# A change to a kernel

A Trainium2 kernel in raw Bass. Each change is traced through the code before it is run; then its result is given, and at the end why.

## The inputs

From the reference program:

~~~python
kernel_name = 'mk_xattn_ffn_d2_seqx_r8_b34d01'
~~~

The reference program's inputs, by name, type and shape:

~~~text
x: float32 [2, 512, 128]
ctx_1024: float32 [2, 77, 128]
L0_xattn_conv_w: float32 [4, 128, 128]
L0_xattn_conv_b: float32 [128]
L0_ffn_router_w: float32 [8, 128]
L0_ffn_router_b: float32 [8]
L0_ffn_W: float32 [8, 128, 256]
L0_ffn_V: float32 [8, 128, 256]
L0_ffn_W_out: float32 [8, 256, 128]
L1_xattn_Wq: float32 [128, 128]
L1_xattn_bq: float32 [128]
L1_xattn_Wk: float32 [128, 128]
L1_xattn_bk: float32 [128]
L1_xattn_Wv: float32 [128, 128]
L1_xattn_bv: float32 [128]
L1_xattn_Wo: float32 [128, 128]
L1_xattn_bo: float32 [128]
L1_ffn_router_w: float32 [160, 128]
L1_ffn_expert_bias: float32 [160]
L1_ffn_w_gate: float32 [160, 64, 128]
L1_ffn_w_down: float32 [160, 128, 64]
L1_ffn_w_gate_shared: float32 [64, 128]
L1_ffn_w_down_shared: float32 [128, 64]
~~~

## The kernel

This version passes the check below. Parts that the changes do not touch are left out, as marked.

~~~python
import concourse.bass as bass
from concourse import mybir
from contextlib import ExitStack
F32 = mybir.dt.float32
F32R = mybir.dt.float32r
BF16 = mybir.dt.bfloat16
ALU = mybir.AluOpType
ACT = mybir.ActivationFunctionType
AX = mybir.AxisListType
P = 128
B, T, C = 2, 512, 77
NT = B * T // P
HALF = 512
EPS = 1e-5
UNITS, RATE = 256, 4
NCONV = (C - RATE) // RATE + 1
CONV_ROWS = NCONV * RATE
E0, HID0, CAPACITY = 8, 256, 256
H, D = 16, 8
GROUPS, HG = 4, 4
STACK = 3 * HG * D
SCALE = D ** -0.5
E1, INTER, TOP, ROUTED_SCALE = 160, 64, 8, 2.5
UNITS0 = 2 * E0
NWAIT0, NH0 = 4, 4
# ... lines 26 to 32 stand in the diff
SELS = EC // 2
BLOCK = E1 // KT
KE = E1 - BLOCK
# ... lines 36 to 53 left out
NSPLIT = _at
# ... lines 55 to 57 left out
RB0, BV, BO, EB = 0, E0, E0 + P, E0 + 2 * P
NROWS = E0 + 2 * P + E1
def build_program(nc, x, ctx, conv_w, conv_b, split_in, consts_in, rows_in, bqk_in, w0_in, sel0_in, w1_in, sel1_in, gate_dram,
                  out):
    stack = ExitStack()
    with stack:
        def sb(name, shape, dt=F32):
            return stack.enter_context(nc.sbuf_tensor(name, shape, dt))
        def sem(name):
            return stack.enter_context(nc.semaphore(name))
        resid = sb("resid", [P, NT, P])
# ... lines 69 to 80 left out
        par_hi = sb("par_hi", [P, NSPLIT], F32R)
# ... lines 82 to 84 left out
        rows = sb("rows", [P, NROWS])
# ... lines 86 to 101 left out
        NE = 8
        gate1 = sb("gate1", [P, 4, NT, E1])
# ... lines 104 to 116 left out
        k3 = sb("k3", [STACK, GROUPS, B, C])
        k3_part = sb("k3_part", [STACK, GROUPS, B, C], F32R)
        stacks = sb("stacks", [P, GROUPS * NT * P + B * H * C], F32R)
        q_stack = stacks[:, 0:GROUPS * NT * P].rearrange("p (g t) -> p g t", g=GROUPS)
        k_stack = stacks[:, GROUPS * NT * P:GROUPS * NT * P + B * H * C].rearrange("p (b h c) -> p b h c", b=B, h=H)
# ... lines 122 to 130 stand in the diff
        prob_parts1 = turned[:, :].bitcast(BF16)[:, 0:3 * NT * BLOCK]\
            .rearrange("p (n g j e) -> p n g j e", n=NT, j=3, e=EC)
        spread = (turned[:, :], more_room[:, :], gate1[:, 2:4, :, :].rearrange("p a n e -> p (a n e)")[:, 0:4 * HALF])
        oT = sb("oT", [P, NT * P])
# ... lines 135 to 154 left out
        waiting0 = [gated[:, :, :].rearrange(flat3), oT[:, :], silu_more[:, 0, :], silu_more[:, 1, :]]
# ... lines 156 to 162 left out
        q_full = (gated[:, 0, :], gated[:, 1, :], hw[:, 0, :], hw[:, 1, :])
        yT = shifted[:, 0:NT, :].rearrange("p n d -> p (n d)")
        xT = yT
        psum = stack.enter_context(nc.psum_tensor("psum", [P, 8, HALF], F32))
        bank = [psum[:, i, :] for i in range(8)]
        acc = bank[6:8]
        def hi(name, a=0, b=None):
            s, e = SPLIT[name]
            return par_hi[:, s + a:(e if b is None else s + b)]
        def lo(name, a=0, b=None):
            s, e = SPLIT[name]
            return par_lo[:, s + a:(e if b is None else s + b)]
        def full(name):
            return par[:, slice(*SPLIT[name])]
# ... lines 177 to 183 stand in the diff
        conv_loaded = sem("conv_loaded")
        par_loaded = sem("par_loaded")
        par_late_loaded = sem("par_late_loaded")
        const_loaded = sem("const_loaded")
        rows_loaded = sem("rows_loaded")
# ... lines 189 to 192 left out
        dve_step = sem("dve_step")
        pool_step = sem("pool_step")
        var_ready = sem("var_ready")
        std_ready = sem("std_ready")
        xn_ready = sem("xn_ready")
# ... lines 198 to 212 left out
        v_psum = sem("v_psum")
# ... lines 214 to 217 left out
        v_ready = sem("v_ready")
        q_psum = sem("q_psum")
        q_hi_ready = sem("q_hi_ready")
        q_lo_ready = sem("q_lo_ready")
        q1_psum = sem("q1_psum")
        q1_hi_ready = sem("q1_hi_ready")
# ... lines 224 to 229 stand in the diff
        q_max_ready = [sem(f"q_max_ready{b}") for b in range(B)]
        scoresT_ready = sem("scoresT_ready")
        exp_done = sem("exp_done")
# ... lines 233 to 238 left out
        proj_done = sem("proj_done")
# ... lines 240 to 279 left out
        y_psum = sem("y_psum")
# ... lines 281 to 291 left out
        l0_silu = sem("l0_silu")
# ... lines 293 to 297 left out
        def unit0(u):
            if u < UNITS0 - 4:
                return divmod(u, 2)
            half, e = divmod(u - (UNITS0 - 4), 2)
            return E0 - 2 + e, half
        def by_part(a):
            return a.rearrange("p (i q) -> p i q", i=2)
# ... lines 305 to 315 stand in the diff
            return a[:, t0:t1, 0:BLOCK].rearrange("p n (g e) -> p n g e", e=EC)
        def period_gates(w):
            r, half, _ = pairs_of(w)
# ... lines 319 to 331 left out
        def load_shifted(eng, b):
# ... lines 333 to 337 left out
            for i, (dst, t, p0, p1, row) in enumerate(pieces):
                if i == 2:
                    eng.wait_ge(rows_zeroed, 2)
                eng.dma_start(dst[p0:p1, t, :], x[b, row:row + p1 - p0, :]).then_inc(shift_loaded, 16)
        block = stack.enter_context(nc.Block())
        @block.sync
        def _(sp):
# ... lines 345 to 348 left out
            sp.wait_ge(zeroed, 1)
            for b in range(B):
                sp.dma_start(addend[UNITS - NCONV - P:P, b * (NT // B) + 1, :],
                             conv_b.unsqueeze(0).broadcast_to([NCONV, P])).then_inc(add_loaded, 16)
                sp.dma_start(addend[T - C - 3 * P:P, b * (NT // B) + 3, :], ctx[b, :, :]).then_inc(add_loaded, 16)
# ... lines 354 to 366 left out
            def spread_gates(r, half):
# ... lines 368 to 376 left out
                for i in range(2):
                    src = rows_of[r % KT - 1, r // KT, i, :, half * HALF:(half + 1) * HALF]
                    sp.dma_start(spread[slot][i * INTER:(i + 1) * INTER, :].rearrange("p (g t) -> p g t", g=ROW_GROUPS),
                                 src.unsqueeze(0).broadcast_to([INTER, ROW_GROUPS, HALF])).then_inc(l1_spread[slot], 16)
# ... lines 381 to 394 left out
            for i, (t0, t1) in enumerate(((0, NT // 2), (NT // 2, NT // 2 + 2), (NT // 2 + 2, NT))):
                sp.wait_ge(out_ready, i + 1)
                sp.dma_start(out.rearrange("b t d -> (b t) d").rearrange("(n p) d -> p n d", p=P)[:, t0:t1, :],
                             resid[:, t0:t1, :]).then_inc(stored, 16)
            sp.wait_ge(stored, 48)
        @block.gpsimd
        def _(pool):
            steps = [0]
            def step(ins):
                steps[0] += 1
                ins.then_inc(pool_step, 1)
                pool.wait_ge(pool_step, steps[0])
            pool.memset(shifted[:, 0:NT, :].rearrange("p (n two) d -> p n two d", two=2)[:, :, 1, :], 0.0)\
                .then_inc(rows_zeroed, 1)
# ... lines 409 to 416 stand in the diff
                    .then_inc(par_lo_ready, 1)
            pool.wait_ge(par_loaded, 16)
# ... lines 419 to 421 left out
            pool.tensor_copy(ident_bf[:, :], ident).then_inc(ident_cast, 1)
            pool.tensor_copy(tri_bf[:, :], const[:, TRI:TRI + E0 * E0]).then_inc(ident_cast, 1)
            def split_part(high, low, full, width, done, count):
                pool.tensor_tensor(high, full, const[:, ONES:ONES + 1].broadcast_to([P, width]), ALU.mult)\
                    .then_inc(done, 1)
                pool.wait_ge(done, count + 1)
                pool.tensor_tensor(low, full, high.bitcast(F32), ALU.subtract).then_inc(done, 1)
                pool.wait_ge(done, count + 2)
            def split0_up(r):
                up = slice(0, 2 * HID0)
                pool.wait_ge(l0_loaded[r % 2], 16 * (r // 2 + 1))
                wait(pool, l0_a, 2 * (r - 1))
                split_part(w_hi[r % 2][:, up], w_lo[r % 2][:, up], raw[r % 2][:, up], 2 * HID0, l0_up_split, 2 * r)
            def split0_down(r):
                down = slice(2 * HID0, 3 * HID0)
                wait(pool, l0_down, 2 * (r - 1))
                split_part(w_hi[r % 2][:, down], w_lo[r % 2][:, down], raw[r % 2][:, down], HID0, l0_down_split, 2 * r)
            def split1(r):
                pool.wait_ge(l1_loaded[r % 2], 16 * (r // 2 + 1))
                if r == 0:
                    pool.wait_ge(l0_down, UNITS0)
# ... lines 443 to 449 left out
            def low_weights1(r):
# ... lines 451 to 454 left out
                pool.tensor_tensor(down_lo[r % NDOWN], raw[r % 2][:, HALF:2 * HALF], down_hi[r % NDOWN].bitcast(F32),
                                   ALU.subtract).then_inc(l1_down_split, 2)
            def keys_low():
                low = slice(2 * HG * D, STACK)
                pool.wait_ge(k3_ready, 2 * GROUPS)
                pool.tensor_tensor(k3_part[low, :, :, :], k3[low, :, :, :], k3_part[low, :, :, :].bitcast(F32),
                                   ALU.subtract).then_inc(k3_parted, 1)
# ... lines 462 to 467 left out
            def queries1_low():
                mid = slice(HG * D, 2 * HG * D)
                for g in range(GROUPS):
                    pool.wait_ge(q1_hi_ready, g + 1)
                    pool.wait_ge(q1_full_ready, g + 1)
                    dst = q_stack[mid, g, T:2 * T]
                    pool.tensor_tensor(dst, q_full[g][mid, :], dst.bitcast(F32), ALU.subtract).then_inc(q1_lo_ready, 1)
            def rows_low():
                for half in range(2):
                    cols = slice(half * HALF, (half + 1) * HALF)
# ... lines 478 to 480 left out
            def gate_rests():
                def rest(k):
                    t0, t1 = GATE_SETS[k]
                    pool.wait_ge(prob_hi_ready, k + 1)
                    pool.tensor_tensor(by_cell(rest1, t0, t1), by_cell(prob1, t0, t1), prob_parts1[:, t0:t1, :, 0, :],
                                       ALU.subtract).then_inc(rest_ready, 1)
                def low(k):
# ... lines 488 to 490 left out
                    pool.tensor_tensor(prob_parts1[:, t0:t1, :, 2, :], by_cell(rest1, t0, t1),
                                       prob_parts1[:, t0:t1, :, 1, :], ALU.subtract).then_inc(prob_low_ready, 1)
                last = len(GATE_SETS) - 1
                rest(0)
                for k in range(1, last + 1):
# ... lines 496 to 521 stand in the diff
            for r in range(2, NUP):
                split1(r)
# ... lines 524 to 528 left out
        def _(act):
            def ln_std(n, t0, t1):
                act.wait_ge(var_ready, n)
# ... lines 532 to 534 left out
            def high_half(n, half):
                act.wait_ge(xT_psum, 2 * (n - 1) + half + 1)
                act.activation(xT_hi[:, half * HALF:(half + 1) * HALF], bank[half], ACT.Copy).then_inc(xT_hi_ready, 1)
            def full_then_high(n, count):
                act.wait_ge(xT_psum, 2 * n - 1)
                act.activation(xT[:, 0:HALF], bank[0], ACT.Copy).then_inc(xT_ready[0], 1)
                for half in range(2):
                    act.wait_ge(xT_ready[half], count)
# ... lines 543 to 547 left out
            act.dma_start(bqk[:, :], bqk_in).then_inc(rows_loaded, 16)
            act.dma_start(rows[:, :], rows_in.broadcast_to([P, NROWS])).then_inc(rows_loaded, 16)
# ... lines 550 to 554 left out
            act.activation(par_hi[:, 0:NEARLY], par[:, 0:NEARLY], ACT.Copy).then_inc(par_hi_ready, 1)
# ... lines 556 to 560 left out
            act.wait_ge(rows_loaded, 32)
            act.activation(ones_row[:, :], const[0:1, ONES:ONES + P], ACT.Copy).then_inc(eb_hi_ready, 1)
            act.activation(eb_hi[:, :], rows[0:1, EB:EB + E1], ACT.Copy).then_inc(eb_hi_ready, 1)
            act.wait_ge(par_late_loaded, 16)
            act.activation(par_hi[:, NEARLY:NSPLIT], par[:, NEARLY:NSPLIT], ACT.Copy).then_inc(par_hi_ready, 1)
            for g in range(GROUPS):
                act.wait_ge(k_psum, g // 2 * 2 + 2)
                for part, dst in ((slice(0, STACK), k3_part), (slice(2 * HG * D, STACK), k3)):
                    act.activation(dst[part, g, :, :], bank[2 + g // 2][part, (g % 2) * B * C:(g % 2 + 1) * B * C]
                                   .rearrange("p (b c) -> p b c", b=B),
                                   ACT.Identity, bias=bqk[part, GROUPS + g:GROUPS + g + 1]).then_inc(k3_ready, 1)
# ... lines 572 to 574 left out
            def silu0(u):
                act.wait_ge(l0_b, u + 1)
                wait(act, l0_gated, u - 1)
                act.activation(by_part(silu0_out[u % 2]), psum[:, 2:4, :], ACT.Silu).then_inc(l0_silu, 1)
            def high0(v):
                act.wait_ge(l0_hw, v + 1)
                wait(act, l0_down, v + 1 - NH0)
                act.activation(h0_hi[v % NH0], weighed0[v % 2], ACT.Copy).then_inc(l0_hi, 1)
            def stack_head(h):
                act.wait_ge(k3_parted, 1)
                act.activation(k_stack[0:STACK, :, h, :], k3_part[:, h // HG, :, :].bitcast(F32), ACT.Copy,
                               scale=const[0:STACK, HMASK + h % HG:HMASK + h % HG + 1]).then_inc(k_stack_ready, 1)
# ... lines 587 to 598 left out
            act.wait_ge(l0_down, UNITS0 - 2)
# ... lines 600 to 603 left out
            for part in range(2):
                cols = slice(part * HALF, (part + 1) * HALF)
                act.wait_ge(l0_hw, v + part + 1)
                act.activation(h0_hi[v % NH0][:, cols], weighed0[v % 2][:, cols], ACT.Copy).then_inc(l0_hi, 1)
            high_half(2, 0)
            act.wait_ge(l0_down, UNITS0)
            act.activation(yT[:, HALF:2 * HALF], acc[1], ACT.Copy).then_inc(yT_ready[1], 1)
            for g in range(GROUPS):
                act.wait_ge(q_psum, g + 1)
                act.activation(q_stack[0:STACK, g, 0:T], bank[2 + g][0:STACK, :], ACT.Identity,
                               bias=bqk[:, g:g + 1]).then_inc(q_hi_ready, 1)
            def head_exp(i):
                act.wait_ge(scoresT_ready, i + 1)
                wait(act, pv_done, i // HG - 1)
                act.activation(exps[:, i % NE, :], bank[head_bank(i)][0:C, :], ACT.Exp, scale=SCALE).then_inc(exp_done, 1)
# ... lines 619 to 664 stand in the diff
            act.activation(oT[:, T:2 * T], bank[1], ACT.Copy).then_inc(oT_ready[1], 1)
            for half in range(2):
# ... lines 667 to 745 left out
        def _(dve):
            steps = [0]
            def step(ins):
                steps[0] += 1
                ins.then_inc(dve_step, 1)
                dve.wait_ge(dve_step, steps[0])
# ... lines 752 to 766 left out
            def statistics_half(half):
                statistics(resid, range(half * NT // 2, (half + 1) * NT // 2)).then_inc(var_ready, 1)
# ... lines 769 to 771 left out
            def low_half(n, half):
                cols = slice(half * HALF, (half + 1) * HALF)
# ... lines 774 to 776 left out
            def conv_operand():
                dve.wait_ge(convT_psum, 1)
                dve.wait_ge(zeroed, 2)
                at = UNITS - NCONV - P
# ... lines 781 to 804 left out
            for half in range(2):
                cols = slice(half * HALF, (half + 1) * HALF)
# ... lines 807 to 810 left out
            dve.wait_ge(rows_loaded, 32)
# ... lines 812 to 815 left out
            def gate0(u, part=slice(0, 2)):
                n, cols = part.stop - part.start, slice(part.start * HALF, part.stop * HALF)
                dve.wait_ge(l0_silu, u + 1)
                dve.wait_ge(l0_a, u + 1)
                dve.tensor_tensor(waiting0[u % NWAIT0][:, cols].rearrange("p (i q) -> p i q", i=n),
                                  silu0_out[u % 2][:, cols].rearrange("p (i q) -> p i q", i=n), psum[:, part, :], ALU.mult)\
                    .then_inc(l0_gated, 1)
            def weigh0(v, part=slice(0, 2)):
                n, cols = part.stop - part.start, slice(part.start * HALF, part.stop * HALF)
                dve.wait_ge(l0_gated, v + part.stop if v == UNITS0 - 1 else v + 1)
                dve.wait_ge(l0_gates, v + 1)
                wait(dve, l0_hi, v - 1)
                wait(dve, l0_lo, v - 1)
                dve.tensor_tensor(weighed0[v % 2][:, cols].rearrange("p (i q) -> p i q", i=n),
                                  waiting0[v % NWAIT0][:, cols].rearrange("p (i q) -> p i q", i=n),
                                  bank[4 + v % 2].unsqueeze(1).broadcast_to([P, n, HALF]), ALU.mult).then_inc(l0_hw, 1)
            def low0(v, part=slice(0, 2)):
                cols = slice(part.start * HALF, part.stop * HALF)
                dve.wait_ge(l0_hi, v + part.start + 1)
                dve.tensor_tensor(h0_lo[v % NH0][:, cols], weighed0[v % 2][:, cols], h0_hi[v % NH0][:, cols].bitcast(F32),
                                  ALU.subtract).then_inc(l0_lo, 1)
# ... lines 837 to 842 left out
            step(dve.tensor_tensor(pair_eq[:, :, :, :].rearrange(flat), pair_eq[:, :, :, :].rearrange(flat),
                                   tri_bf[:, :].unsqueeze(1).broadcast_to([P, NT, E0 * E0]), ALU.mult))
            step(dve.tensor_tensor(pair_gt[:, :, :, :], pair_gt[:, :, :, :], pair_eq[:, :, :, :], ALU.add))
            step(dve.tensor_reduce(rank0[:, :, :], pair_gt[:, :, :, :], AX.X, ALU.add))
            dve.tensor_scalar(chosen0[:, :, :], rank0[:, :, :], 2.0, None, ALU.is_lt).then_inc(chosen_ready, 1)
            dve.tensor_scalar(second0[:, :, :], rank0[:, :, :], 1.0, None, ALU.is_equal)
            dve.tensor_scalar(first0[:, :, :], rank0[:, :, :], 0.0, None, ALU.is_equal)
            step(dve.tensor_reduce(top0[:, 0, :], lg0[:, :, :], AX.X, ALU.max))
# ... lines 851 to 863 stand in the diff
            dve.tensor_tensor(first0[:, :, :], first0[:, :, :],
# ... lines 865 to 871 stand in the diff
                                          float(CAPACITY), comb0[:, :, :], ALU.is_lt, ALU.mult))
            rest = tmp0[:, :, :]
            step(dve.tensor_copy(parts0[:, :, 0, :], comb0[:, :, :]))
# ... lines 875 to 880 stand in the diff
            gate0(2)
            for u in range(FIRST_WEIGHED, UNITS0 - 1):
                for i, v in enumerate(WEIGH0[u]):
                    weigh0(v)
                    if i == 0:
                        gate0(u)
                    low0(v)
            u = UNITS0 - 1
            parts = (slice(0, 1), slice(1, 2))
            weigh0(u - 1)
            for part in parts:
                gate0(u, part)
            low0(u - 1)
# ... lines 894 to 900 stand in the diff
                weigh0(u, part)
            normalise_half(2, 0)
            for part in parts:
                low0(u, part)
            low_half(2, 0)
            def query_low(g):
                mid = slice(HG * D, 2 * HG * D)
                dve.wait_ge(q_hi_ready, g + 1)
# ... lines 909 to 935 stand in the diff
                dve.wait_ge(pv_turned, n + 1)
                pv = bank[0].rearrange("p (t h d) -> p t h d", t=NT // B, h=HG)
                step(dve.reciprocal(inv[:, n % 2, :, :], pv[:, :, :, D]))
                dve.tensor_tensor(onat[:, t0:t0 + NT // B, g * HG * D:(g + 1) * HG * D].rearrange("p t (h d) -> p t h d", h=HG),
                                  pv[:, :, :, 0:D],
                                  inv[:, n % 2, :, :].unsqueeze(3).broadcast_to([P, NT // B, HG, D]), ALU.mult)\
                    .then_inc(onat_ready, 1)
            def copy_group(n):
# ... lines 944 to 994 stand in the diff
            dve.tensor_copy(xT[:, HALF:2 * HALF], bank[1]).then_inc(xT_ready[1], 1)
            def choose(k):
# ... lines 997 to 1011 left out
            def keep_chosen(k):
# ... lines 1013 to 1015 left out
                dve.tensor_tensor(parts1[:, t0:t1, :, 0:3 * EC].rearrange("p n c (j e) -> p (n c) j e", e=EC),
                                  prob_parts1[:, t0:t1, :, :, :].rearrange("p n g j e -> p (n g) j e"),
                                  mask1[:, t0:t1, :].rearrange("p n (g e) -> p (n g) e", e=EC).unsqueeze(2)
                                  .broadcast_to(shape), ALU.mult).then_inc(parts1_ready, 1)
# ... lines 1020 to 1033 left out
            def add_shared():
                dve.wait_ge(shared_down, 1)
                for half in range(2):
                    part = resid[:, half * NT // 2:(half + 1) * NT // 2, :]
# ... lines 1038 to 1083 left out
            dve.wait_ge(y_psum, 3)
            outputs(0, NT // 2, 0)
            dve.wait_ge(half_done, 2)
            for i in range(2):
                cols = slice(i * 2 * P, (i + 1) * 2 * P)
                dve.tensor_copy(yT[:, HALF:2 * HALF][:, cols], acc[1][:, cols]).then_inc(last_yT_ready, 1)
# ... lines 1090 to 1093 left out
        def _(pe):
            mm = nc.tensor.matmul
            def three(dst, w, rhs, start, stop):
                (wh, wl), (rh, rl) = w, rhs
# ... lines 1098 to 1106 stand in the diff
            def transpose_rows(before, t0=0, t1=NT):
                for t in range(t0, t1):
                    pe.wait_ge(xn_ready, before + t + 1)
                    last = nc.tensor.transpose(bank[t // 4][:, (t % 4) * P:(t % 4 + 1) * P], xn[:, t, :], ident)
                    if t % 4 == 3:
                        last.then_inc(xT_psum, 1)
            pe.wait_ge(const_loaded, 16)
            for b in range(B):
                pe.wait_ge(xn_ready, b + 1)
# ... lines 1116 to 1126 left out
            for g in range(GROUPS):
                c = (g * STACK, (g + 1) * STACK)
                three(bank[2 + g // 2][0:STACK, (g % 2) * B * C:(g % 2 + 1) * B * C],
                      (hi("wk", *c), lo("wk", *c)), (hi("ctxT"), lo("ctxT")), True, True).then_inc(k_psum, 1)
# ... lines 1131 to 1134 left out
            last.then_inc(v_psum, 1)
# ... lines 1136 to 1164 left out
            def b0(u):
# ... lines 1166 to 1168 left out
                wait(pe, l0_silu, u)
                ups0(u, HID0, 2, l0_b)
            def a0(u):
                pe.wait_ge(xT_lo_ready, 2)
                wait(pe, l0_gated, u)
                ups0(u, 0, 0, l0_a)
            def gates0(v):
                e, half = unit0(v)
                pe.wait_ge(l0_sel_loaded[e % 2], 16 * (e // 2 + 1))
                if v == 0:
                    pe.wait_ge(combT0_ready, 1)
                    pe.wait_ge(v_ready, B)
                wait(pe, l0_hw, v - 1)
                mm(bank[4 + v % 2], sel[e % 2][0:3 * E0, :], combT0[:, half * HALF:(half + 1) * HALF], start=True, stop=True)\
                    .then_inc(l0_gates, 1)
            def down0(v):
                e, half = unit0(v)
                pe.wait_ge(l0_down_split, 2 * e + 2)
                for part in range(2):
                    pe.wait_ge(l0_lo, v + 1 + (part if v == UNITS0 - 1 else 0))
# ... lines 1189 to 1194 left out
            def transpose_back(n, t0=0, t1=NT):
                for t in range(t0, t1):
# ... lines 1197 to 1199 left out
                    if t % 4 == 3:
                        last.then_inc(y_psum, 1)
            pe.wait_ge(k3_ready, 2 * GROUPS)
# ... lines 1203 to 1210 left out
            for u in range(FIRST_WEIGHED, UNITS0):
                for v in WEIGH0.get(u, (UNITS0 - 2, UNITS0 - 1)):
                    gates0(v)
                b0(u)
                a0(u)
                for v in WEIGH0.get(u - 1, ()):
                    down0(v)
# ... lines 1218 to 1227 stand in the diff
                c = (g * STACK, (g + 1) * STACK)
                pe.wait_ge(xT_lo_ready, 3)
                three(bank[2 + g][0:STACK, :], (hi("wq", *c), lo("wq", *c)), cols(0), True, True).then_inc(q_psum, 1)
            transpose_back(0, NT // 2, NT)
# ... lines 1232 to 1273 stand in the diff
                              exps[:, (n * HG + j) % NE, :], start=True, stop=True)
                last.then_inc(pv_done, 1)
            def turn_group(n):
                pe.wait_ge(pv_copied, n + 1)
                pe.wait_ge(q_max_ready[0], GROUPS)
                wait(pe, onat_ready, n)
                for t in range(NT // B):
                    last = nc.tensor.transpose(bank[0][:, t * P:(t + 1) * P], pv_sb[:, n % 2, t * P:(t + 1) * P], ident)
# ... lines 1282 to 1377 stand in the diff
                    pe.wait_ge(xT_ready[t // 4], 2)
                    last = mm(bank[logits_bank(k)][:, (t - t0) * E1:(t - t0 + 1) * E1], xT[:, t * P:(t + 1) * P], full("rw1"),
                              start=False, stop=t == t1 - 1)
                last.then_inc(logits1, 1)
            for half in range(2):
                mm(acc[half], full("wgs"), xT[:, half * HALF:(half + 1) * HALF], start=True, stop=True)\
# ... lines 1384 to 1408 left out
            def up1(h):
# ... lines 1410 to 1416 left out
                three(bank[i], (up_hi[r % NUP][:, c], up_lo[r % NUP][:, c]), cols(half), True, True).then_inc(l1_up, 1)
            def gates1(w):
                r, half, _ = pairs_of(w)
# ... lines 1420 to 1546 left out
~~~

## The check

Each version is built for the chip and then run in the instruction-level simulator with its race detector on. The run must end, and the outputs must be finite and agree with the reference within bounds. A version can fail by a data race, a semaphore race, a deadlock, NaN or inf, wrong values, a read of memory that it has not written, or a refusal by the build. The simulator fills memory that was never written with NaN and refuses most reads of bytes that still belong to an earlier tile. The race detector takes semaphore waits and drains, with what follows from them, as order. Queue order serves between TensorE's matmuls and transposes, except in the row-tile case below; on another engine it does not order a compute instruction's write after an earlier compute instruction's read, whatever the distance. It also counts as data races, when nothing orders them, two engines on one PSUM bank and 32-partition quadrant, reads included; two matmuls from different row tiles of one tiling mode into one bank and quadrant; and two Pool instructions in which different Q7 cores both read or both write the same 16 partitions, the cores being counted from each operand's start partition. A wait on an engine's compute instruction covers its earlier compute instructions. Most reads of SBUF or PSUM bytes last written under another tensor's name are refused, padding included.

## Change 1, to the kernel above

~~~diff
--- before.py
+++ after.py
@@ -26,7 +26,7 @@
 FIRST_WEIGHED = 3
 WEIGH0 = {3: (0,), 4: (1,), 5: (2,), 6: (3, 4), 7: (5,), 8: (6, 7), 9: (8,), 10: (9,), 11: (10,), 12: (11,), 13: (12,),
           14: (13,)}
-FIRST_KEYS, KEYS_EACH = 4, 2
+FIRST_KEYS, KEYS_EACH = 6, 2
 CELL = 32
 ROW_GROUPS, KT = 4, 4
 EC = E1 // (ROW_GROUPS * KT)
@@ -122,9 +122,8 @@
         values_room = sb("values_room", [P, B * H * CELL])
         v_ones = values_room[0:C, :].rearrange("p (b h c) -> p b h c", b=B, h=H)
         nmax = sb("nmax", [P, NT, H])
+        nmax_pad = sb("nmax_pad", [P, 2, P])
         exps = gate1[0:C, :, :, :].rearrange("p a n e -> p (a n e)")[:, 0:NE * HALF].rearrange("p (i q) -> p i q", i=NE)
-        nmax_pad = gate1[:, :, :, :].rearrange("p a n e -> p (a n e)")[:, NE * HALF:NE * HALF + 2 * 4 * P]\
-            .rearrange("p (i t c) -> p i t c", i=2, t=NT // B)
         pv_sb = turned[:, 0:2 * HALF].rearrange("p (i q) -> p i q", i=2)
         inv = sb("inv", [P, 2, NT // B, HG])
         onat = turned[:, 2 * HALF:4 * HALF].rearrange("p (n d) -> p n d", d=P)
@@ -177,7 +176,6 @@
         ident = const[:, IDENT:IDENT + P]
         rows_zeroed = sem("rows_zeroed")
         zeroed = sem("zeroed")
-        pads_zeroed = sem("pads_zeroed")
         x_loaded = sem("x_loaded")
         shift_loaded = sem("shift_loaded")
         add_loaded = sem("add_loaded")
@@ -224,6 +222,8 @@
         q1_full_ready = sem("q1_full_ready")
         q1_lo_ready = sem("q1_lo_ready")
         scores_ready = sem("scores_ready")
+        halves_added = sem("halves_added")
+        bias_added = sem("bias_added")
         max_taken = sem("max_taken")
         nmax_ready = sem("nmax_ready")
         nmaxT_psum = sem("nmaxT_psum")
@@ -305,11 +305,15 @@
         def wait(eng, s, value):
             if value > 0:
                 eng.wait_ge(s, value)
-        STEPS, TILES = B * GROUPS, NT // B
         def head_bank(i):
             return (2, 3, 5)[i % 3]
         def values_bank(n):
-            return 4 if n < STEPS - 1 else 5
+            return 4 if n < B * GROUPS - 1 else 5
+        def scores_part(n):
+            if n < NT:
+                return n // 2, n % 2 * 2, 2, 2 + n % 2 * 2
+            t, g = divmod(n - NT, GROUPS)
+            return NT // B + t, g, 1, 6 + n % 2
         def logits_bank(k):
             return 2 + k
         def by_cell(a, t0, t1):
@@ -409,8 +413,9 @@
             pool.memset(shifted[:, NT:NT + B, :], 0.0).then_inc(rows_zeroed, 1)
             pool.memset(addend[:, :, :], 0.0).then_inc(zeroed, 1)
             pool.memset(conv_x[:, :, :, :], 0.0).then_inc(zeroed, 1)
+            pool.memset(nmax_pad[:, :, :], 0.0).then_inc(zeroed, 1)
             pool.memset(v_ones[:, :, :, :], 0.0).then_inc(zeroed, 1)
-            pool.wait_ge(zeroed, 3)
+            pool.wait_ge(zeroed, 4)
             pool.memset(v_ones[:, :, :, D:D + 1], 1.0).then_inc(zeroed, 1)
             def par_low(c0, c1):
                 pool.tensor_tensor(par_lo[:, c0:c1], par[:, c0:c1], par_hi[:, c0:c1].bitcast(F32), ALU.subtract)\
@@ -496,26 +501,31 @@
                     rest(k)
                     low(k - 1)
                 low(last)
-            pool.memset(nmax_pad[:, :, :, :], 0.0).then_inc(pads_zeroed, 1)
+            pool.wait_ge(xn_ready, 2 * NT + B)
             split0_up(0)
-            pool.wait_ge(xn_ready, 2 * NT + B)
             split0_up(1)
             pool.wait_ge(chosen_ready, 1)
             split0_down(0)
             split0_down(1)
-            for r in range(2, E0):
+            split0_up(2)
+            for r in range(3, E0):
                 split0_up(r)
-                split0_down(r)
-                if r == 2:
+                if r == 3:
                     keys_low()
-                if r == 3:
+                if r == 4:
                     pool.wait_ge(par_hi_ready, 2)
                     par_low(NEARLY, NSPLIT)
                     pool.wait_ge(par_lo_ready, 2)
+                split0_down(r - 1)
+            split0_down(E0 - 1)
             bias_low()
             queries1_low()
             pool.wait_ge(q1_lo_ready, GROUPS)
-            pool.wait_ge(max_taken, B * GROUPS * (NT // B))
+            pool.wait_ge(halves_added, 2)
+            pool.tensor_tensor(resid[:, :, :], resid[:, :, :], rows[:, BO:BO + P].unsqueeze(1).broadcast_to([P, NT, P]),
+                               ALU.add).then_inc(bias_added, 1)
+            pool.wait_ge(bias_added, 1)
+            pool.wait_ge(max_taken, NT + NT // B * GROUPS)
             for r in range(2):
                 split1(r)
             pool.memset(parts1[:, :, :, :], 0.0).then_inc(parts1_zeroed, 1)
@@ -619,46 +629,38 @@
             def query1(g):
                 mid = slice(HG * D, 2 * HG * D)
                 act.wait_ge(q1_psum, g + 1)
-                act.activation(q_stack[0:STACK, g, T:2 * T], bank[1][0:STACK, :], ACT.Identity,
+                act.activation(q_stack[0:STACK, g, T:2 * T], bank[6 + g % 2][0:STACK, :], ACT.Identity,
                                bias=bqk[:, g:g + 1]).then_inc(q1_hi_ready, 1)
-                act.activation(q_full[g][mid, :], bank[1][mid, :], ACT.Identity,
+                act.activation(q_full[g][mid, :], bank[6 + g % 2][mid, :], ACT.Identity,
                                bias=bqk[mid, g:g + 1]).then_inc(q1_full_ready, 1)
             def maxima(g):
-                act.wait_ge(nmaxT_psum, g + 1)
+                act.wait_ge(nmaxT_psum, NT // B)
                 act.activation(q_stack[STACK:P, g, 0:T], bank[0][STACK:P, :], ACT.Copy).then_inc(q_max_ready[0], 1)
             def copy_group(n):
                 act.wait_ge(pv_done, n + 1)
                 wait(act, pv_turned, n - 1)
                 act.activation(pv_sb[:, n % 2, :], bank[values_bank(n)], ACT.Copy).then_inc(pv_copied, 1)
-            maxima(0)
             ln_std_half(2, 1)
             act.preload_act_table(ACT.Exp)
-            for i in range(0, 4):
+            high_half(2, 1)
+            for g in range(GROUPS):
+                query1(g)
+            maxima(0)
+            maxima(1)
+            head_exp(0)
+            maxima(2)
+            head_exp(1)
+            maxima(3)
+            for i in range(2, 7):
                 head_exp(i)
-            maxima(1)
-            high_half(2, 1)
-            for i in range(4, 7):
+            copy_group(0)
+            for i in range(7, 11):
                 head_exp(i)
-            query1(0)
-            head_exp(7)
-            copy_group(0)
-            maxima(2)
-            for i in range(8, 11):
+            copy_group(1)
+            for i in range(11, 14):
                 head_exp(i)
-            query1(1)
-            head_exp(11)
-            copy_group(1)
-            maxima(3)
-            for i in range(12, 15):
-                head_exp(i)
-            query1(2)
-            head_exp(15)
             copy_group(2)
-            query1(3)
-            for i in range(16, 21):
-                head_exp(i)
-            copy_group(3)
-            for i in range(21, B * H):
+            for i in range(14, B * H):
                 head_exp(i)
             act.preload_act_table(ACT.Sqrt)
             act.wait_ge(oT_psum, 2)
@@ -851,13 +853,7 @@
             step(dve.tensor_tensor(tmp0[:, :, :], lg0[:, :, :], second0[:, :, :], ALU.mult))
             step(dve.tensor_reduce(top0[:, 1, :], tmp0[:, :, :], AX.X, ALU.add))
             dve.tensor_tensor(top0[:, 2, :], top0[:, 1, :], top0[:, 0, :], ALU.subtract).then_inc(diff_ready, 1)
-            dve.wait_ge(v_psum, 1)
-            dve.wait_ge(zeroed, 4)
-            dve.wait_ge(rows_loaded, 32)
-            for b in range(B):
-                dve.tensor_tensor(v_ones[:, b, :, 0:D],
-                                  bank[4][0:C, b * P:(b + 1) * P].rearrange("p (h d) -> p h d", h=H),
-                                  rows[0:C, BV:BV + P].rearrange("p (h d) -> p h d", h=H), ALU.add).then_inc(v_ready, 1)
+            gate0(0)
             dve.wait_ge(tanh_ready, 1)
             dve.tensor_scalar(top0[:, 4, :], top0[:, 3, :], -0.5, 0.5, ALU.mult, ALU.add)
             step(dve.tensor_scalar(top0[:, 5, :], top0[:, 3, :], 0.5, 0.5, ALU.mult, ALU.add))
@@ -865,7 +861,6 @@
                               top0[:, 4, :].unsqueeze(2).broadcast_to([P, NT, E0]), ALU.mult)
             step(dve.tensor_tensor(second0[:, :, :], second0[:, :, :],
                                    top0[:, 5, :].unsqueeze(2).broadcast_to([P, NT, E0]), ALU.mult))
-            gate0(0)
             step(dve.tensor_tensor(comb0[:, :, :], first0[:, :, :], second0[:, :, :], ALU.add))
             dve.wait_ge(place_ready, 1)
             step(dve.scalar_tensor_tensor(comb0[:, :, :], bank[7][:, 0:NT * E0].rearrange("p (n e) -> p n e", n=NT),
@@ -875,6 +870,13 @@
             step(dve.tensor_tensor(rest, comb0[:, :, :], parts0[:, :, 0, :], ALU.subtract))
             step(dve.tensor_copy(parts0[:, :, 1, :], rest))
             dve.tensor_tensor(parts0[:, :, 2, :], rest, parts0[:, :, 1, :], ALU.subtract).then_inc(parts0_ready, 1)
+            dve.wait_ge(v_psum, 1)
+            dve.wait_ge(zeroed, 5)
+            dve.wait_ge(rows_loaded, 32)
+            for b in range(B):
+                dve.tensor_tensor(v_ones[:, b, :, 0:D],
+                                  bank[4][0:C, b * P:(b + 1) * P].rearrange("p (h d) -> p h d", h=H),
+                                  rows[0:C, BV:BV + P].rearrange("p (h d) -> p h d", h=H), ALU.add).then_inc(v_ready, 1)
             gate0(1)
             dve.wait_ge(combT0_psum, 1)
             dve.tensor_copy(combT0[:, :], bank[6].bitcast(BF16)[0:3 * E0, :]).then_inc(combT0_ready, 1)
@@ -894,7 +896,12 @@
             def add_half(half, at, ready, value):
                 part = resid[:, half * NT // 2:(half + 1) * NT // 2, :]
                 dve.wait_ge(ready, value)
-                step(dve.tensor_tensor(part, part, bank[at].rearrange("p (n d) -> p n d", d=P), ALU.add))
+                last = dve.tensor_tensor(part, part, bank[at].rearrange("p (n d) -> p n d", d=P), ALU.add)
+                if ready is y_psum:
+                    last.then_inc(halves_added, 1)
+                    dve.wait_ge(halves_added, value)
+                else:
+                    step(last)
             add_half(0, 0, y_psum, 1)
             statistics_half(0)
             for part in parts:
@@ -909,27 +916,23 @@
                 dst = q_stack[mid, g, 0:T]
                 dve.scalar_tensor_tensor(dst, bank[2 + g][mid, :], bqk[mid, g:g + 1], dst.bitcast(F32),
                                          ALU.add, ALU.subtract).then_inc(q_lo_ready, 1)
-            def take_max(k, t0, t1):
-                b, g = divmod(k, GROUPS)
-                for t in range(t0, t1):
-                    n = k * TILES + t
-                    dve.wait_ge(scores_ready, n + 1)
-                    dve.tensor_reduce(nmax[:, b * TILES + t, g * HG:(g + 1) * HG],
-                                      bank[6 + n % 2][:, 0:HG * C].rearrange("p (h c) -> p h c", h=HG),
-                                      AX.X, ALU.max, negate=True).then_inc(max_taken, 1)
-            def part_max(k):
-                b, g = divmod(k, GROUPS)
-                dve.wait_ge(max_taken, (k + 1) * TILES)
-                if k == 0:
-                    dve.wait_ge(pads_zeroed, 1)
-                wait(dve, nmaxT_psum, k - 1)
-                src = nmax[:, b * TILES:(b + 1) * TILES, g * HG:(g + 1) * HG]
-                dst, low = (nmax_pad[:, k % 2, :, STACK + i * H + g * HG:STACK + i * H + (g + 1) * HG] for i in range(2))
-                step(dve.tensor_copy(dst.bitcast(F32R), src))
-                dve.tensor_tensor(low.bitcast(F32R), src, dst, ALU.subtract).then_inc(nmax_ready, 1)
             def copy_max(g):
-                dve.wait_ge(nmaxT_psum, GROUPS + g + 1)
+                dve.wait_ge(nmaxT_psum, NT)
                 dve.tensor_copy(q_stack[STACK:P, g, T:2 * T], bank[1][STACK:P, :]).then_inc(q_max_ready[1], 1)
+            def take_max(n):
+                t, g, count, at = scores_part(n)
+                dve.wait_ge(scores_ready, n + 1)
+                dve.tensor_reduce(nmax[:, t, g * HG:(g + count) * HG].rearrange("p (k h) -> p k h", k=count),
+                                  psum[:, at:at + count, 0:HG * C].rearrange("p k (h c) -> p k h c", h=HG),
+                                  AX.X, ALU.max, negate=True).then_inc(max_taken, 1)
+                if g + count < GROUPS:
+                    return
+                dve.wait_ge(max_taken, n + 1)
+                wait(dve, nmaxT_psum, t - 1)
+                dst = nmax_pad[:, t % 2, STACK:STACK + H]
+                step(dve.tensor_copy(dst.bitcast(F32R), nmax[:, t, :]))
+                dve.tensor_tensor(nmax_pad[:, t % 2, STACK + H:P].bitcast(F32R), nmax[:, t, :], dst, ALU.subtract)\
+                    .then_inc(nmax_ready, 1)
             def normalise_group(n):
                 b, g = divmod(n, GROUPS)
                 t0 = b * (NT // B)
@@ -944,51 +947,48 @@
                 dve.wait_ge(pv_done, n + 1)
                 wait(dve, pv_turned, n - 1)
                 dve.tensor_copy(pv_sb[:, n % 2, :], bank[values_bank(n)]).then_inc(pv_copied, 1)
-            def whole_max(k):
-                take_max(k, 0, TILES)
-                part_max(k)
-            def max_and_copy(k):
-                take_max(k, 0, TILES // 2)
-                copy_max(k - 1 - GROUPS)
-                take_max(k, TILES // 2, TILES)
-                part_max(k)
             query_low(0)
             query_low(1)
             add_half(1, 1, y_psum, 2)
-            statistics_half(1)
-            whole_max(0)
             query_low(2)
             query_low(3)
-            whole_max(1)
+            statistics_half(1)
+            take_max(0)
+            take_max(1)
             normalise_half(2, 1)
+            take_max(2)
+            take_max(3)
             low_half(2, 1)
-            whole_max(2)
-            whole_max(3)
-            whole_max(4)
-            max_and_copy(5)
+            for n in range(4, NT):
+                take_max(n)
+            for n in range(NT, NT + 3 * GROUPS):
+                take_max(n)
             normalise_group(0)
-            max_and_copy(6)
+            for n in range(NT + 3 * GROUPS, NT + 4 * GROUPS):
+                take_max(n)
             normalise_group(1)
-            step(dve.tensor_tensor(resid[:, :, :], resid[:, :, :],
-                                   rows[:, BO:BO + P].unsqueeze(1).broadcast_to([P, NT, P]), ALU.add))
+            copy_max(0)
             normalise_group(2)
+            copy_max(1)
+            copy_max(2)
+            copy_group(3)
+            copy_max(3)
+            normalise_group(3)
             copy_group(4)
-            max_and_copy(7)
-            normalise_group(3)
-            copy_max(3)
-            copy_group(5)
-            normalise_group(4)
             dve.wait_ge(oT_psum, 1)
             dve.tensor_copy(oT[:, 0:T], bank[6]).then_inc(oT_ready[0], 1)
+            normalise_group(4)
+            copy_group(5)
+            dve.wait_ge(bias_added, 1)
+            add_half(0, 7, proj_done, 1)
+            normalise_group(5)
             copy_group(6)
-            normalise_group(5)
-            add_half(0, 7, proj_done, 1)
+            normalise_group(6)
             copy_group(7)
-            normalise_group(6)
             normalise_group(7)
             statistics_half(0)
             normalise_half(3, 0)
-            add_half(1, 0, proj_done, 2)
+            add_half(1, 6, proj_done, 2)
             statistics_half(1)
             normalise_half(3, 1)
             dve.wait_ge(xT_psum, 6)
@@ -1098,9 +1098,6 @@
                 mm(dst, wh, rh, start=start, stop=False)
                 mm(dst, wh, rl, start=False, stop=False)
                 return mm(dst, wl, rh, start=False, stop=stop)
-            def filler(at, count):
-                for _ in range(count):
-                    mm(bank[at], hi("wq", 0, P), par_hi[:, 0:HALF], start=True, stop=True)
             def cols(half):
                 c = slice(half * HALF, (half + 1) * HALF)
                 return xT_hi[:, c], xT_lo[:, c]
@@ -1218,10 +1215,6 @@
             pe.wait_ge(l0_gated, UNITS0 + 1)
             transpose_back(0, 0, NT // 2)
             down0(UNITS0 - 2)
-            pe.wait_ge(l0_silu, UNITS0)
-            filler(2, 4)
-            pe.wait_ge(var_ready, 3)
-            filler(2, 5)
             transpose_rows(2 * NT + B, 0, NT // 2)
             down0(UNITS0 - 1)
             for g in range(GROUPS):
@@ -1232,42 +1225,39 @@
             def queries1(g):
                 c = (g * STACK, (g + 1) * STACK)
                 pe.wait_ge(xT_lo_ready, 4)
-                wait(pe, q1_full_ready, g)
-                three(bank[1][0:STACK, :], (hi("wq", *c), lo("wq", *c)), cols(1), True, True).then_inc(q1_psum, 1)
-            def scores(k, t0, t1):
-                b, g = divmod(k, GROUPS)
-                if b == 0:
-                    pe.wait_ge(q_lo_ready, g + 1)
+                wait(pe, q1_full_ready, g - 1)
+                three(bank[6 + g % 2][0:STACK, :], (hi("wq", *c), lo("wq", *c)), cols(1), True, True).then_inc(q1_psum, 1)
+            def scores(n):
+                t, g0, count, at = scores_part(n)
+                b = t // (NT // B)
+                if n < NT:
+                    pe.wait_ge(q_lo_ready, g0 + count)
                 else:
-                    pe.wait_ge(q1_lo_ready, g + 1)
-                for t in range(t0, t1):
-                    n = k * TILES + t
-                    wait(pe, max_taken, n - 1)
-                    mm(bank[6 + n % 2][:, 0:HG * C], q_stack[0:STACK, g, (b * TILES + t) * P:(b * TILES + t + 1) * P],
-                       k_stack[0:STACK, b, g * HG:(g + 1) * HG, :].rearrange("p h c -> p (h c)"),
-                       start=True, stop=True).then_inc(scores_ready, 1)
-            def turn_max(k):
-                b, g = divmod(k, GROUPS)
-                pe.wait_ge(nmax_ready, k + 1)
-                wait(pe, q_max_ready[b], g)
-                if k == GROUPS:
-                    pe.wait_ge(q1_full_ready, GROUPS)
-                for t in range(TILES):
-                    last = nc.tensor.transpose(bank[b][:, t * P:(t + 1) * P], nmax_pad[:, k % 2, t, :], ident)
-                last.then_inc(nmaxT_psum, 1)
+                    pe.wait_ge(q1_lo_ready, GROUPS)
+                wait(pe, max_taken, n - 1)
+                for k in range(count):
+                    g = g0 + k
+                    last = mm(bank[at + k][:, 0:HG * C], q_stack[0:STACK, g, t * P:(t + 1) * P],
+                              k_stack[0:STACK, b, g * HG:(g + 1) * HG, :].rearrange("p h c -> p (h c)"),
+                              start=True, stop=True)
+                last.then_inc(scores_ready, 1)
+            def turn_max(t):
+                pe.wait_ge(nmax_ready, t + 1)
+                nc.tensor.transpose(bank[t // 4][:, (t % 4) * P:(t % 4 + 1) * P], nmax_pad[:, t % 2, :], ident)\
+                    .then_inc(nmaxT_psum, 1)
             def heads(i0, i1):
                 for i in range(i0, i1):
                     b, h = divmod(i, H)
                     pe.wait_ge(q_max_ready[b], h // HG + 1)
                     if i == 0:
-                        pe.wait_ge(q_lo_ready, GROUPS)
+                        pe.wait_ge(max_taken, NT)
                     wait(pe, exp_done, i - 2)
                     mm(bank[head_bank(i)][0:C, :], k_stack[:, b, h, :], q_stack[:, h // HG, b * T:(b + 1) * T],
                        start=True, stop=True).then_inc(scoresT_ready, 1)
             def values(n):
                 b, g = divmod(n, GROUPS)
                 pe.wait_ge(exp_done, HG * (n + 1))
-                if n < STEPS - 1:
+                if n < B * GROUPS - 1:
                     wait(pe, pv_copied, n)
                 for j in range(HG):
                     last = mm(bank[values_bank(n)][CELL * j:CELL * (j + 1), :], v_ones[:, b, g * HG + j, :],
@@ -1282,96 +1272,105 @@
                 last.then_inc(pv_turned, 1)
             def turn_output(b):
                 pe.wait_ge(onat_ready, (b + 1) * GROUPS)
-                if b == 0:
-                    pe.wait_ge(max_taken, STEPS * TILES)
-                else:
-                    pe.wait_ge(q_max_ready[1], GROUPS)
+                pe.wait_ge(max_taken, NT + NT // B * GROUPS)
+                pe.wait_ge(q_max_ready[1], GROUPS)
                 for t in range(NT // B):
                     last = nc.tensor.transpose(bank[(6, 1)[b]][:, t * P:(t + 1) * P], onat[:, b * (NT // B) + t, :], ident)
                 last.then_inc(oT_psum, 1)
             def project(b):
                 pe.wait_ge(oT_ready[b], 1)
-                if b == 0:
-                    pe.wait_ge(max_taken, STEPS * TILES)
                 for t in range(NT // B):
                     c = slice((b * (NT // B) + t) * P, (b * (NT // B) + t + 1) * P)
-                    last = mm(bank[(7, 0)[b]][:, t * P:(t + 1) * P], oT[:, c], full("wo"), start=True, stop=True)
+                    last = mm(bank[(7, 6)[b]][:, t * P:(t + 1) * P], oT[:, c], full("wo"), start=True, stop=True)
                 last.then_inc(proj_done, 1)
             pe.wait_ge(k_stack_ready, H)
             pe.wait_ge(k_rows_ready, B)
-            scores(0, 0, 4)
-            filler(0, 3)
-            scores(1, 0, 2)
-            filler(0, 3)
+            for n in range(3):
+                scores(n)
             turn_max(0)
-            scores(1, 2, 4)
-            heads(0, 4)
-            scores(2, 0, 2)
+            transpose_rows(2 * NT + B, NT // 2, NT)
+            for n in range(3, 6):
+                scores(n)
             turn_max(1)
-            transpose_rows(2 * NT + B, NT // 2, NT)
-            heads(4, 7)
-            scores(2, 2, 4)
             queries1(0)
+            queries1(1)
+            scores(6)
+            scores(7)
+            turn_max(2)
+            queries1(2)
+            queries1(3)
+            turn_max(3)
+            heads(0, 1)
+            scores(NT)
+            scores(NT + 1)
+            heads(1, 2)
+            scores(NT + 2)
+            heads(2, 3)
+            scores(NT + 3)
+            heads(3, 4)
+            scores(NT + 4)
+            scores(NT + 5)
+            heads(4, 5)
+            turn_max(4)
+            scores(NT + 6)
+            heads(5, 6)
+            scores(NT + 7)
+            scores(NT + 8)
+            heads(6, 7)
             values(0)
             heads(7, 8)
-            scores(3, 0, 2)
-            turn_max(2)
-            scores(3, 2, 4)
-            heads(8, 11)
-            queries1(1)
+            scores(NT + 9)
+            turn_max(5)
+            heads(8, 9)
+            scores(NT + 10)
+            heads(9, 10)
+            scores(NT + 11)
+            turn_group(0)
+            scores(NT + 12)
+            heads(10, 11)
+            scores(NT + 13)
             values(1)
             heads(11, 12)
-            scores(4, 0, 2)
-            turn_max(3)
-            scores(4, 2, 4)
-            heads(12, 15)
-            queries1(2)
+            turn_max(6)
+            scores(NT + 14)
+            heads(12, 13)
+            scores(NT + 15)
+            turn_group(1)
+            heads(13, 14)
             values(2)
+            heads(14, 15)
+            turn_max(7)
             heads(15, 16)
-            turn_group(0)
-            queries1(3)
-            scores(5, 0, 2)
-            turn_max(4)
-            scores(5, 2, 4)
-            heads(16, 19)
+            turn_group(2)
+            heads(16, 17)
             values(3)
-            heads(19, 20)
-            turn_group(1)
-            scores(6, 0, 2)
-            turn_max(5)
-            scores(6, 2, 4)
-            heads(20, 23)
-            turn_group(2)
+            heads(17, 21)
+            turn_group(3)
+            heads(21, 22)
             values(4)
+            heads(22, 23)
+            turn_output(0)
             heads(23, 24)
-            turn_group(3)
-            scores(7, 0, 2)
-            turn_max(6)
-            scores(7, 2, 4)
-            heads(24, 27)
+            turn_group(4)
+            heads(24, 25)
             values(5)
-            heads(27, 28)
-            turn_group(4)
-            turn_max(7)
-            turn_output(0)
-            heads(28, 31)
+            heads(25, 26)
+            project(0)
+            heads(26, 27)
+            turn_group(5)
+            heads(27, 30)
             values(6)
-            heads(31, 32)
-            turn_group(5)
-            project(0)
+            heads(30, 32)
+            turn_group(6)
             values(7)
-            turn_group(6)
             turn_group(7)
             turn_output(1)
             project(1)
-            filler(5, 4)
             pe.wait_ge(eb_lo_ready, 1)
             for k, (t0, t1) in enumerate(GATE_SETS):
                 for i, part in enumerate((eb_hi, eb_lo)):
                     mm(bank[logits_bank(k)][:, 0:(t1 - t0) * E1].rearrange("p (n e) -> p n e", e=E1), ones_row[:, :],
                        part[:, :].unsqueeze(1).broadcast_to([1, t1 - t0, E1]), start=i == 0, stop=False)
-            pe.wait_ge(var_ready, 6)
-            filler(5, 4)
             transpose_rows(3 * NT + B)
             for k, (t0, t1) in enumerate(GATE_SETS):
                 for t in range(t0, t1):
~~~

### Trace

1. The hunks, in order.
 - `FIRST_KEYS` goes 4 to 6: ACT timing of `stack_head`.
 - `nmax_pad` leaves the tail of `gate1` and becomes its own [P, 2, P] F32 tensor (1024 B per partition).
 - `pads_zeroed` goes; `halves_added` and `bias_added` come.
 - `scores_part` replaces `STEPS` and `TILES`.
 - Pool: new memset on `zeroed`, an earlier `xn_ready` wait, a skewed `split0_down`, `resid` plus bias row, and a new `max_taken` target.
 - ACT: `query1` moves to banks 6/7, `maxima` waits once for four turns, exps and copies are reordered.
 - DVE: `gate0(0)` earlier, `v_ones` later, new `take_max`, reordered tail, second projection read from bank 6.
 - PE: fillers and their waits go; scores, turns, queries, heads and projections are rearranged.

2. `zeroed`. Increments are addend 1, conv_x 2, `nmax_pad` 3, `v_ones` 4, then after `pool.wait_ge(zeroed, 4)` the ones column 5. DVE now has `dve.wait_ge(zeroed, 5)` before the v add; the conv wait for 2 keeps its meaning. Does a turn read unwritten pad columns? Columns 0..95 come from the memset and 96..127 from the two DVE writes. DVE passed 5 before them, and PE waits for `nmax_ready`. Closed.

3. `exps` takes 8*512 = 4096 of the 5120 elements of `gate1`, unaffected. The SBUF total cannot be formed from the printed lines; growth is 1 KiB.

4. Pool order: up0, up1, down0, down1, up2, up3, keys_low, down2, up4, down3, ..., up7, down6, down7. Deadlock with PE? `down0(4)` runs at u = 7 and needs down2. Before it stands up3, needing `l0_a` 4 (u = 3), and down2 needs `l0_down` 2 (u = 5). Mid: `down0(8)` at u = 10 needs down4, behind up5 (`l0_a` 8, u = 7) and `l0_down` 6 (u = 8). Last: `down0(12)` at u = 14 needs down6, behind up7 (`l0_a` 12, u = 11) and `l0_down` 10 (u = 11). `down0(13)` at u = 15 needs down7, `l0_down` 12 (u = 13). Also `b0(13)` needs up7, behind down5, `l0_down` 8 (u = 9). No cycle. `raw` has two slots: up(r+1) follows down(r-1), so a reload of that slot need not wait on later work. SP's load waits are left out.

5. `FIRST_KEYS = 6` with two heads each covers 16 heads in units 6..13, below 16. The ACT loop is left out. `keys_low` needs only up3 before it, available by u = 6.

6. DVE layer 0. `gate0(0)` now follows `diff_ready`, so the tanh can proceed whatever its place against `silu0(0)`. It no longer precedes `comb0` directly, but `step(...)` on `second0` covers `first0`. The `v_ones` add reads bank 4 later; can PE overwrite it? `gates0(0)` has `pe.wait_ge(v_ready, B)`. Closed.

7. Removed filler waits `l0_silu` 16 and `var_ready` 3. Do the queries overwrite banks 2, 3 before silu 15 reads them? They wait for `xT_lo_ready` 3; that DVE instruction follows `gate0(15)`, which waited for `l0_silu` 16. Banks 4, 5 were read by `weigh0`, also earlier on DVE. The transposes into bank 0 wait for `xn_ready`, after `add_half(0)` read it. Closed.

8. `scores_part`: n = 0 gives t 0, groups 0-1, banks 2-3; n = 1 groups 2-3, banks 4-5; n = 7 t 3, banks 4-5; n = 8 t 4, group 0, bank 6; n = 23 t 7, group 3, bank 7. Total 24 = `NT + NT // B * GROUPS`. scores(0) waits `q_lo_ready` 2, and scores(1) waits 4, so the query banks are read. Reuse waits `max_taken` n-1, which covers n-2. The reduce input is [P, 2, 4, 77]; the Trainium skill's Advanced Engine Details page says one instruction may read several PSUM banks. The output is [P, 2, 4]. Legal.

9. Pads: slot t%2, `wait(dve, nmaxT_psum, t - 1)` means turn t-2 is done. All 16 heads are written at 96+h and 112+h, the same rows as the old layout used. Turns 0..3 fill bank 0, turns 4..7 bank 1. Bank 0 was last read by `low_half(2, 0)`, before `nmax_ready` 1. Bank 1 was last read by `low_half(2, 1)`, before `nmax_ready` 5. `maxima` waits for 4 turns, `copy_max` for 8. Values agree.

10. Queries of half 1 go to banks 6, 7. They wait `xT_lo_ready` 4, which follows ACT's `high_half(2, 1)`, itself after the read of `acc[1]`. g = 2 waits `q1_full_ready` 1, and g = 3 waits 2. `q_full` lies on `gated` and `hw`; their DVE readers precede `low_half(2, 1)`. scores(8) waits `q1_lo_ready` 4, so both banks are read. Closed.

11. Pool bias on `resid`. Can it write while DVE still reads for statistics and normalise (2, 1)? `halves_added` 2 alone does not order them. Pool also waited `q1_lo_ready` 4, which rests on `q1_psum`, on `xT_lo_ready` 4, on `low_half(2, 1)`, after both reads. `rows` is covered because DVE waited `rows_loaded` 32 before `halves_added`. DVE's next add waits `bias_added` 1. Both operands are SBUF. Closed.

12. Deadlock run of the attention. PE scores 0-2, turn 0 (take 1), transposes (normalise after take 1), scores 3-5 (take 3), turn 1, queries 0-1, scores 6-7, turn 2, queries 2-3, turn 3. ACT does the four `query1` before `maxima(0)`, matching. heads(0) waits `max_taken` 8, so banks 2, 3, 5 are free. scores(20) needs `max_taken` 19, DVE's `normalise_group(0)` comes after take 19, and `turn_group(0)` is issued before scores(20). take 23 needs `nmaxT_psum` 6: turns 0-5 are issued. `turn_group(1)` needs `pv_copied` 2, ACT's after exp 10, with heads to 12 issued.

13. Later: heads(16) needs `copy_max(0)`, which needs turn 7, issued before. heads(20) needs `copy_max(1)`, after `normalise_group(2)`, after `turn_group(2)`, issued. `turn_group(3)` needs DVE `copy_group(3)`, pv_done 4 issued. `turn_output(0)` needs `onat_ready` 4 and `copy_max(3)`, both before DVE's `oT_psum` wait. `turn_group(4)` needs copy 4, also before it. `turn_group(5)` needs copy 5, after normalise 4, with `turn_group(4)` issued. `turn_group(6)` needs copy 6, after `proj_done` 1, with `project(0)` issued. values(7) and turn 7 follow. No cycle.

14. `pv_copied` is raised by ACT for 0-2 and DVE for 3-7. Can they swap? Copy 3 waits `pv_done` 4, and values(3) waited `pv_copied` 3. Ordered.

15. Projections: bank 7 follows `max_taken` 24 in `turn_output(0)`. Bank 6 for `project(1)` follows PE's earlier wait `oT_ready[0]`. `add_half(1, 6, ...)` matches. Later `acc` matmuls follow `xT_ready`, after both adds. Logit banks 2-4 are free through `exp_done` 32 and `pv_copied` 8. Bank 1 transposes follow `oT_ready[1]`.

16. Pool's `max_taken` 24 is reachable without Pool's later work. What `split1` overlays is in left-out lines; the target still means every score part has been taken.

17. Nothing printed fails. The riskiest access is Pool's in-place `resid` add, closed by the chain through `pool.wait_ge(q1_lo_ready, GROUPS)` and `dve.wait_ge(bias_added, 1)`. Residual doubt is the unseen space total and unseen overlays. The forecast is a pass.

Verdict before the run: it passes the check (chance of passing: 80 in 100).

### Result

The version passed the check. It also gave the right result on a Trainium2 chip.

## Why change 1 passed

A near version failed with a data race:

~~~text
PsumBankConflict: PSUM bank conflict (core 0): DVE READ(psum) and the earlier PE WRITE(psum) both use PSUM bank 0, partitions 0-31, and nothing orders them: the earlier instruction is PE instruction #578 and engine DVE is only synchronized with PE instructions through #570.
Prior Instruction I-3774 :  PE Matmult wait:S[xn_ready]>=28 out=[dt.float32@psum_set+128:[[4096, 128], [1, 128]]] in=[dt.float32@const_set:[[468, 128], [1, 128]], dt.float32@xn_set+128:[[1280, 128], [1, 128]]] start_tensor_calc=True stop_tensor_calc=True is_transpose=True tile_size=(128, 128) tile_position=(0, 0) 
[cut]
~~~

From that version to this one:

~~~diff
--- before.py
+++ after.py
@@ -989,5 +989,5 @@
             statistics_half(0)
             normalise_half(3, 0)
-            add_half(1, 0, proj_done, 2)
+            add_half(1, 6, proj_done, 2)
             statistics_half(1)
             normalise_half(3, 1)
@@ -1282,5 +1282,5 @@
                 for t in range(NT // B):
                     c = slice((b * (NT // B) + t) * P, (b * (NT // B) + t + 1) * P)
-                    last = mm(bank[(7, 0)[b]][:, t * P:(t + 1) * P], oT[:, c], full("wo"), start=True, stop=True)
+                    last = mm(bank[(7, 6)[b]][:, t * P:(t + 1) * P], oT[:, c], full("wo"), start=True, stop=True)
                 last.then_inc(proj_done, 1)
             pe.wait_ge(k_stack_ready, H)
~~~

The easiest place to break was the end of the attention, where the change also removes `pe.wait_ge(var_ready, 6)`. `transpose_rows(3 * NT + B)` starts its first half once `normalise_half(3, 0)` raises `xn_ready`. DVE does that before it reads the second projection, so the transposes may fill bank 0 early. The new kernel keeps the projection out of the way: `project(1)` writes `bank[(7, 6)[b]]` and DVE reads it by `add_half(1, 6, proj_done, 2)`.

The near version kept bank 0 in both lines. Its message names the PE transpose with `xn_ready` >= 28, which is 26 + 1 + 1, so t = 1 in bank 0. The DVE read is likely `add_half(1, 0, proj_done, 2)`, covered only through PE #570, likely the last matmul of `project(1)`. By the check's rule, two engines on one bank and quadrant need an order. In the kernel before the change, `var_ready` 6 gave it: likely raised by the `statistics_half(1)` after that add.

Bank 6 is safe before and after. `oT[:, 0:T]` is copied out of it before `oT_ready[0]`, which `project(0)` awaited. The later `acc` matmuls follow the wait `xT_ready[1]` >= 2, and DVE raises that count after the add.

The trace in hindsight. Step 15 decided it: bank 6 free through `oT_ready[0]`, the read matched by `add_half(1, 6, ...)`, and the later `acc` matmuls after both adds. The trace did not reach the main risk in full: step 7 lists the removed `l0_silu` 16 and `var_ready` 3 waits but not `var_ready` 6, and step 15 does not ask whether the bank 0 transposes can run before the second projection is read. Step 17 therefore picked the Pool add as riskiest. Steps 3, 4, 5, 10 (the read of `acc[0]`) and 16 touch left-out lines, as does step 15 for the logit banks. The result settles the open doubts on space and overlays in this build.

To carry over. When a change removes a wait beside filler matmuls, list each later PE write that the wait also held back, and check that its PSUM bank is not still awaiting a read on another engine.
